# Filler matmuls on the tensor engine around the two scale-broadcast steps of a quantized FFN, with the waits that guard them

A Trainium2 kernel in raw Bass, reviewed for correctness before it was run.

## The reference

~~~python
import numpy as np
import jax
import jax.numpy as jnp
def _softmax(x, axis=-1):
    return jax.nn.softmax(x, axis=axis)
def _gelu(x):
    return jax.nn.gelu(x, approximate=True)
def _silu(x):
    return jax.nn.silu(x)
def _sigmoid(x):
    return jax.nn.sigmoid(x)
def _layernorm(x, axis=-1, eps=1e-05):
    m = jnp.mean(x, axis=axis, keepdims=True)
    v = jnp.var(x, axis=axis, keepdims=True)
    return (x - m) / jnp.sqrt(v + eps)
def _scatter_add(tgt, idx, src, axis=0):
    return tgt.at[idx].add(src)
def _segment_sum(src, seg, n):
    return jax.ops.segment_sum(src, seg, n)
kernel_name = 'mk_adaln_ffn_d1_seqx_r2_1dd338'
def setup_inputs(seed: int=0):
    np.random.seed(seed)
    _w = jnp.asarray
    def _rec_inputs():
        import jax
        import jax.numpy as jnp
        _rk = jax.random.key(seed)
        x = 0.000341 + 1 * jax.random.normal(jax.random.fold_in(_rk, 1), (4, 1024, 512), jnp.float32)
        _lenS = 1024 - jax.random.randint(jax.random.fold_in(_rk, 7), (4,), 0, max(1, 1024 // 4) + 1, jnp.int32)
        _lenS2 = 1024 - jax.random.randint(jax.random.fold_in(_rk, 8), (4,), 0, max(1, 1024 // 4) + 1, jnp.int32)
        cond_512 = -0.003599 + 1.01223 * jax.random.normal(jax.random.fold_in(_rk, 11), (4, 256), jnp.float32)
        return (x, cond_512)
    x, cond_512 = _rec_inputs()
    def _L0_cond_setup():
        import jax, jax.numpy as jnp
        import numpy as np
        B, L, D = (8, 1024, 512)
        key = jax.random.key(seed)
        k0, k1, k2, k3 = jax.random.split(key, 4)
        hidden0 = jax.random.normal(k0, (B, D // 2), dtype=jnp.float32)
        hidden1 = jax.random.normal(k1, (B, D // 2), dtype=jnp.float32)
        x = jax.random.normal(k2, (B, L, D), dtype=jnp.float32)
        W = jax.random.normal(k3, (3 * D, D), dtype=jnp.float32) * (1.0 / np.sqrt(3 * D))
        b = jnp.zeros((D,), dtype=jnp.float32)
        return {'hidden0': hidden0, 'hidden1': hidden1, 'x': x, 'W': W, 'b': b}
    _L0_cond_all = _L0_cond_setup()
    _L0_cond_in = {k: v for k, v in _L0_cond_all.items() if k in ('W', 'b')}
    del _L0_cond_all
    def _L0_ffn_setup():
        import jax, jax.numpy as jnp
        import numpy as np
        EPS = 1e-08
        def _ste(x, q):
            return x + jax.lax.stop_gradient(q - x)
        def quant_act_uint8(x):
            s = jax.lax.stop_gradient(jnp.maximum(jnp.max(x), EPS)) / 255.0
            q = jnp.clip(jnp.round(x / s), 0.0, 255.0) * s
            return (_ste(x, q), s)
        def quant_weight_int8_perchannel(w):
            s = jax.lax.stop_gradient(jnp.maximum(jnp.max(jnp.abs(w), axis=1, keepdims=True), EPS)) / 127.0
            q = jnp.clip(jnp.round(w / s), -128.0, 127.0) * s
            return (_ste(w, q), s[:, 0])
        def quant_bias_int32(b, s_in, s_w):
            s = jax.lax.stop_gradient(s_in * s_w)
            q = jnp.round(b / s) * s
            return _ste(b, q)
        def quant_linear(x, w, b):
            xq, s_in = quant_act_uint8(x)
            wq, s_w = quant_weight_int8_perchannel(w)
            bq = quant_bias_int32(b, s_in, s_w)
            return jnp.einsum('btd,fd->btf', xq, wq) + bq
        key = jax.random.key(seed)
        k1, k2, k3, k4, k5 = jax.random.split(key, 5)
        B, S, D, F = (4, 1024, 512, 2048)
        return {'x': jax.random.normal(k1, (B, S, D), dtype=jnp.float32), 'w1': jax.random.normal(k2, (F, D), dtype=jnp.float32) * (1.0 / np.sqrt(D)), 'b1': jax.random.normal(k3, (F,), dtype=jnp.float32) * 0.01, 'w2': jax.random.normal(k4, (D, F), dtype=jnp.float32) * (1.0 / np.sqrt(F)), 'b2': jax.random.normal(k5, (D,), dtype=jnp.float32) * 0.01}
    _L0_ffn_all = _L0_ffn_setup()
    _L0_ffn_in = {k: v for k, v in _L0_ffn_all.items() if k in ('w1', 'b1', 'w2', 'b2')}
    del _L0_ffn_all
    return {'x': x, 'cond_512': cond_512, 'L0_cond_W': _L0_cond_in['W'], 'L0_cond_b': _L0_cond_in['b'], 'L0_ffn_w1': _L0_ffn_in['w1'], 'L0_ffn_b1': _L0_ffn_in['b1'], 'L0_ffn_w2': _L0_ffn_in['w2'], 'L0_ffn_b2': _L0_ffn_in['b2']}
def reference(x, cond_512, L0_cond_W, L0_cond_b, L0_ffn_w1, L0_ffn_b1, L0_ffn_w2, L0_ffn_b2):
    import jax
    import jax.numpy as jnp
    def _L0_cond_ref(hidden0, hidden1, x, W, b):
        import jax, jax.numpy as jnp
        import numpy as np
        B, L, D = (8, 1024, 512)
        hidden = jnp.concatenate([hidden0, hidden1], axis=-1)
        x_mean = jnp.mean(x, axis=1, keepdims=True)
        ones_L = jnp.ones((1, L, 1), dtype=x.dtype)
        fused = jnp.concatenate([x, x_mean * ones_L, hidden[:, None, :] * ones_L], axis=-1)
        relation = jax.nn.relu(jnp.einsum('bld,do->blo', fused, W) + b)
        return relation
    def _L0_ffn_ref(x, w1, b1, w2, b2):
        import jax, jax.numpy as jnp
        import numpy as np
        EPS = 1e-08
        def _ste(x, q):
            return x + jax.lax.stop_gradient(q - x)
        def quant_act_uint8(x):
            s = jax.lax.stop_gradient(jnp.maximum(jnp.max(x), EPS)) / 255.0
            q = jnp.clip(jnp.round(x / s), 0.0, 255.0) * s
            return (_ste(x, q), s)
        def quant_weight_int8_perchannel(w):
            s = jax.lax.stop_gradient(jnp.maximum(jnp.max(jnp.abs(w), axis=1, keepdims=True), EPS)) / 127.0
            q = jnp.clip(jnp.round(w / s), -128.0, 127.0) * s
            return (_ste(w, q), s[:, 0])
        def quant_bias_int32(b, s_in, s_w):
            s = jax.lax.stop_gradient(s_in * s_w)
            q = jnp.round(b / s) * s
            return _ste(b, q)
        def quant_linear(x, w, b):
            xq, s_in = quant_act_uint8(x)
            wq, s_w = quant_weight_int8_perchannel(w)
            bq = quant_bias_int32(b, s_in, s_w)
            return jnp.einsum('btd,fd->btf', xq, wq) + bq
        h = jax.nn.relu(quant_linear(x, w1, b1))
        return quant_linear(h, w2, b2)
    x = x + _L0_ffn_ref(_L0_cond_ref(cond_512, cond_512, x, L0_cond_W, L0_cond_b), L0_ffn_w1, L0_ffn_b1, L0_ffn_w2, L0_ffn_b2)
    return x
_drawn_inputs = setup_inputs
def setup_inputs(seed=0):
    import zlib
    import numpy as np
    out = dict(_drawn_inputs(seed))
    spreads = {'L0_cond_b': (0.0, 0.1)}
    factors = {'L0_ffn_b1': 8.0, 'L0_ffn_b2': 6.253}
    for name, (base, spread) in spreads.items():
        noise = np.random.default_rng([zlib.crc32(name.encode()), seed]).standard_normal(out[name].shape)
        drawn = base * np.exp(spread * noise) if base else spread * noise
        out[name] = jnp.asarray(drawn.astype(out[name].dtype))
    for name, factor in factors.items():
        out[name] = (out[name] * factor).astype(out[name].dtype)
    return out
~~~

## The kernel before

This version passed the check below.

~~~python
from contextlib import ExitStack
import concourse.bass as bass
from concourse import mybir
ALU = mybir.AluOpType
ACT = mybir.ActivationFunctionType
AX = mybir.AxisListType
F32 = mybir.dt.float32
F32R = mybir.dt.float32r
BF16 = mybir.dt.bfloat16
I32 = mybir.dt.int32
I16 = mybir.dt.int16
I8 = mybir.dt.int8
U8 = mybir.dt.uint8
P = 128
TB = 512
EPS = 1e-8
LOWEST = -3.0e38
INT_EDGE = 2.0 ** 31
BANKS = 8
def adaln_quantized_ffn(nc, x, cond, cond_w, cond_b, w1, b1, w2, b2, out):
    B, S, D = x.shape
    C = cond.shape[1]
    F = w1.shape[0]
    T = B * S
    NB = T // TB
    KD = D // P
    FT = F // P
    TJ = TB // P
    KC = 2 * KD
    CK = C // P
    Q = P // 4
    SLOTS = NB // 2
    FQ = FT // 4
    WC = 4 * D
    HB = FT * TB
    assert S == 2 * TB and D == TB and F == WC and NB == 2 * B == 2 * KD and NB % 4 == 0
    x_blocks = x.rearrange("b s d -> (b s) d").rearrange("(n p j) d -> n p (j d)", p=P, j=TJ)
    out_blocks = out.rearrange("b s d -> (b s) d").rearrange("(n p j) d -> n p (j d)", p=P, j=TJ)
    cw_rows = cond_w.rearrange("(k p) o -> p k o", p=P)
    w1_chunks = w1.rearrange("(c j p) d -> c p j d", p=P, j=4)
    w2_chunks = w2.rearrange("(c p) f -> c p f", p=P)
    spill = nc.dram_tensor("hidden_spill", [SLOTS, P, HB], F32, kind="Internal").ap()
    with ExitStack() as ctx:
        def sb(name, shape, dt=F32, stack=ctx):
            return stack.enter_context(nc.sbuf_tensor(name, shape, dt))
        def sem(name):
            return ctx.enter_context(nc.semaphore(name))
        ident = sb("ident", [P, P])
        ident_bf = sb("ident_bf", [P, P], BF16)
        ones_row = sb("ones_row", [1, P])
        fold = sb("fold", [P, B])
        condb_col = sb("condb_col", [P, KD])
        b1_col = sb("b1_col", [P, FT])
        xsum = sb("xsum", [P, NB * KD])
        raw_max = sb("raw_max", [P, NB * KD])
        bias1 = sb("bias1", [P, KD, B])
        bias1_inv = sb("bias1_inv", [P, KD, B])
        top1 = sb("top1", [P, B, KD])
        col = sb("col", [P, 1])
        peak = sb("peak", [1, 1])
        s_in = sb("s_in", [P, 1])
        s_in_inv = sb("s_in_inv", [P, 1])
        wmax = sb("wmax", [P, 2, 4])
        winv = sb("winv", [P, 2, 4])
        sw1 = sb("sw1", [P, FT])
        sw2 = sb("sw2", [P, KD])
        s1 = sb("s1", [P, FT])
        s1_inv = sb("s1_inv", [P, FT])
        qb1 = sb("qb1", [P, FT])
        qb1_t = sb("qb1_t", [P, FT])
        qb1_i = sb("qb1_i", [P, FT], I32)
        hmax = sb("hmax", [P, FT])
        htop = sb("htop", [P, FT])
        s_h = sb("s_h", [P, 1])
        s_h_inv = sb("s_h_inv", [P, 1])
        s_quant = sb("s_quant", [P, FT])
        s2_b = sb("s2_b", [P, D])
        b2_b = sb("b2_b", [P, D])
        steps = sb("steps", [P, 2, 4, TB], I16)
        w1_t = sb("w1_t", [P, KD, F], BF16)
        w2_t = sb("w2_t", [P, FT, D], BF16)
        pool_r = sb("pool_r", [P, NB * 1024])
        pool_q = sb("pool_q", [P, 2 * WC])
        with ExitStack() as first:
            x_in = sb("x_in", [P, 2, TJ, D], F32, first)
            x_hi = sb("x_hi", [P, 2, KD, TB], F32R, first)
            x_lo = sb("x_lo", [P, 2, KD, TB], F32R, first)
            cw_hi = sb("cw_hi", [P, KD, D], F32R, first)
            cw_lo = sb("cw_lo", [P, KD, D], F32R, first)
        hidden = sb("hidden", [P, SLOTS * HB])
        raw = hidden[:, 2 * HB:4 * HB]
        cw_in = pool_r[:, 0:KD * D].rearrange("p (k o) -> p k o", k=KD)
        cw_rest = pool_r[:, KD * D:3 * KD * D].rearrange("p (k o) -> p k o", k=KC)
        w_steps = pool_r[:, 3 * KD * D:3 * KD * D + WC // 4].bitcast(I8)
        w_bf = pool_r[:, 3 * KD * D + WC // 4:3 * KD * D + WC // 4 + WC // 2].bitcast(BF16)
        rows = pool_r[:, 15 * WC // 4:4 * WC]
        cond_rows = rows[0:B, 0:C].rearrange("b (k p) -> b k p", k=CK)
        condb_rows = rows[0:KD, C:C + P]
        b1_rows = rows[0:FT, C + P:C + 2 * P]
        bias_in = rows[:, 0:(KD + CK) * Q].rearrange("p (k q) -> p k q", q=Q)
        act_q = pool_r[:, :].bitcast(BF16)
        x_res = pool_r
        w_in = pool_q[:, :].rearrange("p (b c) -> p b c", b=2)
        hid_q = [w1_t[:, :, :].rearrange("p k f -> p (k f)").rearrange("p (f t) -> p f t", t=TB),
                 pool_q[:, :].bitcast(BF16).rearrange("p (f t) -> p f t", t=TB)]
        bias_parts = steps[:, 0, 0:2, :].bitcast(F32).rearrange("p a b -> p (a b)")
        b2_tmp = steps[:, 1, 0:2, :].bitcast(F32).rearrange("p a b -> p (a b)")
        steps_u8 = steps[:, :, :, :].bitcast(U8).rearrange("p a b t -> p (a b t)")
        bank = [ctx.enter_context(nc.psum_tensor(f"bank{i}", [P, 512], F32)) for i in range(BANKS)]
        XT = bank[0:4]
        REL = bank[4:6]
        WT = [bank[6][:, :].bitcast(BF16), bank[7][:, :].bitcast(BF16)]
        x0_landed = sem("x0_landed")
        x_landed = [sem("x_landed0"), sem("x_landed1")]
        cw_landed = [sem(f"cw_landed{k}") for k in range(KD)]
        rest_landed = sem("rest_landed")
        rows_landed = sem("rows_landed")
        b2_landed = sem("b2_landed")
        w_landed = [sem("w_landed0"), sem("w_landed1")]
        zeroed = sem("zeroed")
        ident_ready = sem("ident_ready")
        dve_step = sem("dve_step")
        cols_turned = sem("cols_turned")
        cw_hi_ready = sem("cw_hi_ready")
        cw_lo_ready = sem("cw_lo_ready")
        x_turned = sem("x_turned")
        hi_ready = sem("hi_ready")
        lo_ready = sem("lo_ready")
        rel_done = sem("rel_done")
        rel_taken = sem("rel_taken")
        winv_ready = sem("winv_ready")
        sw_ready = sem("sw_ready")
        w_steps_ready = sem("w_steps_ready")
        w_bf_ready = sem("w_bf_ready")
        w_turned = sem("w_turned")
        w_taken = sem("w_taken")
        mean_ready = sem("mean_ready")
        bias_done = sem("bias_done")
        parts_ready = sem("parts_ready")
        top_ready = sem("top_ready")
        top_turned = sem("top_turned")
        peak_ready = sem("peak_ready")
        peak_spread = sem("peak_spread")
        s_in_ready = sem("s_in_ready")
        act_steps_ready = sem("act_steps_ready")
        first_act_ready = sem("first_act_ready")
        act_q_ready = sem("act_q_ready")
        sw2_spread = sem("sw2_spread")
        sw2_copied = sem("sw2_copied")
        h_done = sem("h_done")
        h_taken = sem("h_taken")
        spilled = [sem("spilled0"), sem("spilled1")]
        reloaded = [sem("reloaded0"), sem("reloaded1")]
        xres_landed = [sem("xres_landed0"), sem("xres_landed1")]
        s_quant_ready = sem("s_quant_ready")
        steps_ready = sem("steps_ready")
        first_hid_ready = sem("first_hid_ready")
        hid_ready = sem("hid_ready")
        y_done = sem("y_done")
        y_taken = sem("y_taken")
        sums_ready = sem("sums_ready")
        stored = [sem("stored0"), sem("stored1")]
        last_pieces = [(j, bank[TJ + j], slice(0, D)) for j in range(TJ - 1)]
        last_pieces += [(TJ - 1, bank[BANKS - 1], slice(0, D // 2)), (TJ - 1, bank[0], slice(D // 2, D))]
        block = ctx.enter_context(nc.Block())
        @block.sync
        def _(sp):
            def load_x(n, par):
                sp.dma_start(x_in[:, par, :, :].rearrange("p j d -> p (j d)"),
                             x_blocks[bass.ds(n, 1), :, :].rearrange("a p c -> (a p) c")
                             ).then_inc(x_landed[par], 16)
            def load_w(chunks, n, par):
                dst = w_in[:, par, :]
                src = chunks[bass.ds(n, 1)]
                if chunks is w1_chunks:
                    dst = dst.rearrange("p (j d) -> p j d", j=4)
                    src = src.rearrange("a p j d -> (a p) j d")
                else:
                    src = src.rearrange("a p f -> (a p) f")
                sp.dma_start(dst, src).then_inc(w_landed[par], 16)
            for par in range(2):
                sp.sem_inc(spilled[par], 16)
                sp.sem_inc(reloaded[par], 16)
            for h, landed in enumerate((x0_landed, x_landed[0])):
                half = slice(h * TJ // 2, (h + 1) * TJ // 2)
                sp.dma_start(x_in[:, 0, half, :].rearrange("p j d -> p (j d)"),
                             x_blocks[0, :, half.start * D:half.stop * D]).then_inc(landed, 16)
            for k in range(KD):
                sp.dma_start(cw_in[:, k, :], cw_rows[:, k, :]).then_inc(cw_landed[k], 16)
            load_x(1, 1)
            load_w(w1_chunks, 0, 0)
            load_w(w1_chunks, 1, 1)
            sp.dma_start(cw_rest, cw_rows[:, KD:3 * KD, :]).then_inc(rest_landed, 16)
            sp.dma_start(b2_b[:, :], b2.partition_broadcast(P)).then_inc(b2_landed, 16)
            for n in range(2):
                sp.wait_ge(x_turned, KD * (n + 1))
                load_x(n + 2, n)
                sp.wait_ge(w_steps_ready, 4 * (n + 1))
                load_w(w1_chunks, n + 2, n)
            with sp.Fori(1, 3) as it:
                for par in range(2):
                    n = 2 * it + par
                    sp.wait_ge(x_turned, KD * (n + 1))
                    load_x(n + 2, par)
                    sp.wait_ge(w_steps_ready, 4 * (n + 1))
                    load_w(w2_chunks, n - 2, par)
            with sp.Fori(0, SLOTS // 2) as it:
                for par in range(2):
                    n = 2 * it + par
                    sp.wait_ge(spilled[par], 16 + 16 * FQ * it)
                    for q in range(FQ):
                        sp.wait_ge(h_taken, BANKS + FT * n + 4 * (q + 1))
                        sp.dma_start(
                            spill[bass.ds(n, 1), :, q * 4 * TB:(q + 1) * 4 * TB].rearrange("a p c -> (a p) c"),
                            hidden[:, bass.ds(n * HB + q * 4 * TB, 4 * TB)]).then_inc(spilled[par], 16)
            for i in range(SLOTS):
                sp.wait_ge(h_done, FT * (2 * i + 2))
                sp.wait_ge(xres_landed[i % 2], 16 * (i // 2))
                sp.dma_start(x_res[:, i * WC:(i + 1) * WC], x_blocks[i + SLOTS]).then_inc(xres_landed[i % 2], 16)
            for par in range(2):
                sp.wait_ge(spilled[par], 16 + 16 * FQ * SLOTS // 2)
            def reload(n, it, par):
                sp.wait_ge(reloaded[par], 16 + 16 * FQ * it)
                for q in range(FQ):
                    sp.wait_ge(hid_ready, 2 + FQ * n + q + 1)
                    sp.dma_start(
                        hidden[:, bass.ds(n * HB + q * 4 * TB, 4 * TB)],
                        spill[bass.ds(n, 1), :, q * 4 * TB:(q + 1) * 4 * TB].rearrange("a p c -> (a p) c")
                    ).then_inc(reloaded[par], 16)
            def store(n, slot, blk, par):
                sp.wait_ge(y_taken, 2 + n + 1)
                sp.dma_start(out_blocks[bass.ds(blk, 1), :, :].rearrange("a p c -> (a p) c"),
                             x_res[:, bass.ds(slot * WC, WC)]).then_inc(stored[par], 16)
            with sp.Fori(0, SLOTS // 2) as it:
                for par in range(2):
                    reload(2 * it + par, it, par)
                for par in range(2):
                    n = 2 * it + par
                    store(n, n, n + SLOTS, par)
                    sp.wait_ge(stored[par], 16 * (it + 1))
                    sp.wait_ge(xres_landed[par], 16 * (SLOTS // 2 + it))
                    sp.dma_start(x_res[:, bass.ds(n * WC, WC)],
                                 x_blocks[bass.ds(n, 1), :, :].rearrange("a p c -> (a p) c")
                                 ).then_inc(xres_landed[par], 16)
            for n in range(SLOTS - 1):
                store(n + SLOTS, n, n, n % 2)
            n = SLOTS - 1
            for i, (j, _, cols) in enumerate(last_pieces):
                sp.wait_ge(y_taken, 2 + NB - 1 + i + 1)
                sp.dma_start(out_blocks[n, :, j * D + cols.start:j * D + cols.stop],
                             x_res[:, n * WC + j * D + cols.start:n * WC + j * D + cols.stop]
                             ).then_inc(stored[1], 16)
            sp.wait_ge(stored[0], 16 * SLOTS)
            sp.wait_ge(stored[1], 16 * (SLOTS - 1 + len(last_pieces)))
        @block.gpsimd
        def _(pool):
            pool.memset(ident[:, :], 0.0).then_inc(zeroed, 1)
            pool.memset(ident_bf[:, :], 0.0).then_inc(zeroed, 1)
            pool.wait_ge(zeroed, 2)
            for m in (ident, ident_bf):
                pool.affine_select(out=m[:, :], in_=m[:, :], compare_op=ALU.not_equal, fill=1.0, base=0,
                                   pattern=[[-1, P]], channel_multiplier=1).then_inc(ident_ready, 1)
        @block.tensor
        def _(pe):
            pe.sem_inc(w_turned, 1)
            pe.wait_ge(ident_ready, 2)
            def turn_x(n, it, par):
                pe.wait_ge(x_landed[par], 16 * (it + 1))
                for k in range(KD):
                    pe.wait_ge(lo_ready, KD * (n - 1) + k + 1)
                    for j in range(TJ):
                        mm = pe.transpose(XT[k][:, j * P:(j + 1) * P], x_in[:, par, j, k * P:(k + 1) * P],
                                          ident[:, :])
                    mm.then_inc(x_turned, 1)
            def relation(n, par, ot):
                pe.wait_ge(rel_taken, KD * n + ot + 1)
                for k in range(KD):
                    if ot == 0:
                        pe.wait_ge(lo_ready, KD * n + k + 1)
                        pe.wait_ge(cw_lo_ready, k + 1)
                    for m, (w, v) in enumerate(((cw_hi, x_hi), (cw_hi, x_lo), (cw_lo, x_hi))):
                        mm = pe.matmul(REL[ot % 2][:, :], w[:, k, ot * P:(ot + 1) * P], v[:, par, k, :],
                                       start=(k == 0 and m == 0), stop=(k == KD - 1 and m == 2))
                mm.then_inc(rel_done, 1)
            def turn_w(n, half):
                if half == 0:
                    pe.wait_ge(w_bf_ready, 1 + n + 1)
                pe.wait_ge(w_taken, 1 + 2 * n + half)
                for t in range(8):
                    c = (8 * half + t) * P
                    mm = pe.transpose(WT[half][:, t * P:(t + 1) * P], w_bf[:, c:c + P], ident_bf[:, :])
                mm.then_inc(w_turned, 1)
            for h, landed in enumerate((x0_landed, x_landed[0])):
                pe.wait_ge(landed, 16)
                for k in range(KD):
                    for j in range(h * TJ // 2, (h + 1) * TJ // 2):
                        mm = pe.transpose(XT[k][:, j * P:(j + 1) * P], x_in[:, 0, j, k * P:(k + 1) * P],
                                          ident[:, :])
                    if h == 1:
                        mm.then_inc(x_turned, 1)
            pe.wait_ge(rows_landed, 48)
            turned = bank[7]
            for k in range(CK):
                pe.transpose(turned[:, k * B:(k + 1) * B], cond_rows[:, k, :], ident[0:B, 0:B])
            pe.transpose(turned[:, 64:64 + KD], condb_rows, ident[0:KD, 0:KD])
            pe.transpose(turned[:, 128:128 + FT], b1_rows, ident[0:FT, 0:FT]).then_inc(cols_turned, 1)
            with pe.Fori(0, NB // 2 - 1) as it:
                for par in range(2):
                    n = 2 * it + par
                    relation(n, par, 0)
                    turn_x(n + 1, it + par, 1 - par)
                    for ot in range(1, KD):
                        relation(n, par, ot)
                    for half in range(2):
                        turn_w(n, half)
            n = NB - 2
            relation(n, 0, 0)
            turn_x(n + 1, NB // 2 - 1, 1)
            for ot in range(1, KD):
                relation(n, 0, ot)
            for half in range(2):
                turn_w(n, half)
            pe.wait_ge(mean_ready, 2)
            pe.wait_ge(lo_ready, KD * (NB - 1) + 1)
            pe.wait_ge(rest_landed, 16)
            for k in range(KC):
                v = bias_in[:, k if k < KD else KD + (k - KD) % CK, :]
                mm = pe.matmul(XT[0][(k % 4) * Q:(k % 4 + 1) * Q, :], v, cw_rest[:, k, :],
                               start=(k < 4), stop=(k >= KC - 4))
            mm.then_inc(bias_done, 1)
            n = NB - 1
            for ot in range(2):
                relation(n, 1, ot)
            pe.wait_ge(lo_ready, KD * NB)
            pe.wait_ge(parts_ready, 1)
            for k in range(KD):
                mm = pe.matmul(XT[3][:, k * B:(k + 1) * B], bias_parts[:, k * P:(k + 1) * P], fold[:, :],
                               start=True, stop=True)
            mm.then_inc(bias_done, 1)
            relation(n, 1, 2)
            for half in range(2):
                turn_w(n, half)
            pe.wait_ge(sw_ready, NB)
            for k in range(KD):
                mm = pe.matmul(XT[2][:, k * P:(k + 1) * P], sw2[:, k:k + 1].to_broadcast([P, P]),
                               ident[:, :], start=True, stop=True)
            mm.then_inc(sw2_spread, 1)
            relation(n, 1, KD - 1)
            def spread_peak(count):
                pe.wait_ge(top_ready, count)
                pe.transpose(XT[0][0:1, 0:P], col[:, :], ident[:, :]).then_inc(top_turned, 1)
                pe.wait_ge(peak_ready, count)
                pe.matmul(XT[1][:, 0:1], ones_row[:, :], peak[:, :], start=True, stop=True
                          ).then_inc(peak_spread, 1)
            spread_peak(1)
            pe.wait_ge(w_taken, 2 + 2 * NB)
            pe.wait_ge(sw2_copied, 1)
            def product1(n, ft):
                pe.wait_ge(h_taken, FT * n + ft + 1)
                for k in range(KD):
                    mm = pe.matmul(bank[ft % BANKS][:, :], w1_t[:, k, ft * P:(ft + 1) * P],
                                   act_q[:, bass.ds(n * (KD * TB) + k * TB, TB)],
                                   start=(k == 0), stop=(k == KD - 1))
                mm.then_inc(h_done, 1)
            pe.wait_ge(h_taken, BANKS)
            for k in range(KD):
                pe.wait_ge(first_act_ready, k + 1)
                for ft in range(BANKS):
                    mm = pe.matmul(bank[ft][:, :], w1_t[:, k, ft * P:(ft + 1) * P], act_q[:, k * TB:(k + 1) * TB],
                                   start=(k == 0), stop=(k == KD - 1))
                    if k == KD - 1:
                        mm.then_inc(h_done, 1)
            for ft in range(BANKS, FT):
                product1(0, ft)
            for blocks in ((1, SLOTS), (SLOTS, NB)):
                with pe.Fori(*blocks) as n:
                    pe.wait_ge(act_q_ready, 1 + n + 1)
                    for ft in range(FT):
                        product1(n, ft)
            spread_peak(2)
            pe.sem_inc(y_done, 1)
            def product2(n, par, tiles, first=False):
                for ft in range(FT):
                    if first and ft < 4:
                        pe.wait_ge(first_hid_ready, ft + 1)
                    elif ft % 4 == 0:
                        pe.wait_ge(hid_ready, 2 + FQ * n + ft // 4 + 1)
                    for j in tiles:
                        mm = pe.matmul(bank[TJ * par + j][:, :], hid_q[par][:, ft, j * P:(j + 1) * P],
                                       w2_t[:, ft, :], start=(ft == 0), stop=(ft == FT - 1))
                mm.then_inc(y_done, 1)
            for n in range(2):
                pe.wait_ge(y_taken, n + 1)
                product2(n, n, range(TJ), first=(n == 0))
            with pe.Fori(1, NB // 2 - 1) as it:
                for par in range(2):
                    pe.wait_ge(y_taken, 2 * it + par + 1)
                    product2(2 * it + par, par, range(TJ))
            pe.wait_ge(y_taken, NB - 2 + 1)
            product2(NB - 2, 0, range(TJ))
            pe.wait_ge(y_taken, NB - 1 + 1)
            for i, (j, y_bank, cols) in enumerate(last_pieces):
                if i == TJ:
                    pe.wait_ge(y_taken, NB + 1)
                for ft in range(FT):
                    if i == 0 and ft % 4 == 0:
                        pe.wait_ge(hid_ready, 2 + FQ * (NB - 1) + ft // 4 + 1)
                    mm = pe.matmul(y_bank[:, cols], hid_q[1][:, ft, j * P:(j + 1) * P], w2_t[:, ft, cols],
                                   start=(ft == 0), stop=(ft == FT - 1))
                mm.then_inc(y_done, 1)
        @block.scalar
        def _(act):
            def take_hi(n, par, chunks=range(KD)):
                for k in chunks:
                    act.wait_ge(x_turned, KD * n + k + 1)
                    act.activation(x_hi[:, par, k, :], XT[k][:, :], ACT.Copy,
                                   accum_out=xsum[:, bass.ds(n * KD + k, 1)]).then_inc(hi_ready, 1)
            def quantize_w(n, par, w2_rows):
                act.wait_ge(winv_ready, n + 1)
                act.wait_ge(w_bf_ready, 1 + n)
                for j in range(4):
                    act.activation(w_steps[:, j * D:(j + 1) * D], w_in[:, par, j * D:(j + 1) * D], ACT.Copy,
                                   scale=winv[:, par, 0 if w2_rows else j:1 if w2_rows else j + 1]).then_inc(w_steps_ready, 1)
            def take_w1(n, half):
                act.wait_ge(w_turned, 1 + 2 * n + half + 1)
                for j in range(2):
                    ft = 4 * n + 2 * half + j
                    ins = act.activation(
                        w1_t[:, :, bass.ds(ft * P, P)],
                        WT[half][:, j * KD * P:(j + 1) * KD * P].rearrange("p (k f) -> p k f", k=KD), ACT.Copy)
                ins.then_inc(w_taken, 1)
            def take_w2(n, half):
                act.wait_ge(w_turned, 1 + 2 * n + half + 1)
                act.activation(w2_t[:, 8 * half:8 * half + 8, bass.ds((n - KD) * P, P)],
                               WT[half][:, :].rearrange("p (f d) -> p f d", f=8), ACT.Copy
                               ).then_inc(w_taken, 1)
            act.dma_start(cond_rows, cond.rearrange("b (k p) -> b k p", p=P)).then_inc(rows_landed, 16)
            act.dma_start(condb_rows, cond_b.rearrange("(k p) -> k p", p=P)).then_inc(rows_landed, 16)
            act.dma_start(b1_rows, b1.rearrange("(k p) -> k p", p=P)).then_inc(rows_landed, 16)
            act.sem_inc(act_q_ready, 2)
            act.sem_inc(act_steps_ready, SLOTS + 1)
            for k in range(KD):
                take_hi(0, 0, [k])
                act.wait_ge(cw_landed[k], 16)
                act.activation(cw_hi[:, k, :], cw_in[:, k, :], ACT.Copy).then_inc(cw_hi_ready, 1)
            with act.Fori(0, KD // 2) as it:
                for par in range(2):
                    n = 2 * it + par
                    take_hi(n + 1, 1 - par)
                    quantize_w(n, par, False)
                    for half in range(2):
                        take_w1(n, half)
            for n in range(KD, NB):
                if n + 1 < NB:
                    take_hi(n + 1, (n + 1) % 2)
                quantize_w(n, n % 2, True)
                for half in range(2):
                    take_w2(n, half)
            act.wait_ge(sw2_spread, 1)
            act.activation(s2_b[:, :], XT[2][:, :], ACT.Copy).then_inc(sw2_copied, 1)
            act.wait_ge(s_in_ready, 1)
            act_steps = steps_u8[:, 0:KD * TB]
            def quantize_act(n, b):
                act.wait_ge(act_q_ready, 1 + n)
                for k in range(KD):
                    ins = act.activation(act_steps[:, k * TB:(k + 1) * TB],
                                         raw[:, bass.ds((n * KD + k) * TB, TB)], ACT.Identity,
                                         scale=s_in_inv[:, 0:1], bias=bias1_inv[:, k, bass.ds(b, 1)])
                ins.then_inc(act_steps_ready, 1)
                act.wait_ge(act_steps_ready, SLOTS + 1 + n + 1)
                act.activation(act_q[:, bass.ds(n * (KD * TB), KD * TB)], act_steps, ACT.Copy
                               ).then_inc(act_q_ready, 1)
            quantize_act(1, 0)
            with act.Fori(1, B) as b:
                for par in range(2):
                    quantize_act(2 * b + par, b)
            def quantize_hidden(n, slot, q):
                act.wait_ge(hid_ready, FQ * n + q + 1)
                for f in range(4):
                    ft = 4 * q + f
                    ins = act.activation(steps[:, q % 2, f, :], hidden[:, bass.ds(slot * HB + ft * TB, TB)],
                                         ACT.Copy, scale=s_quant[:, ft:ft + 1])
                ins.then_inc(steps_ready, 1)
            act.wait_ge(s_quant_ready, 1)
            act.sem_inc(steps_ready, 1)
            for q in range(1, FQ):
                quantize_hidden(0, 0, q)
            for q in range(FQ):
                quantize_hidden(1, 1, q)
            with act.Fori(2, SLOTS) as slot:
                for q in range(FQ):
                    quantize_hidden(slot, slot, q)
            with act.Fori(0, SLOTS // 2) as it:
                for par in range(2):
                    slot = 2 * it + par
                    act.wait_ge(reloaded[par], 16 + 16 * FQ * (it + 1))
                    for q in range(FQ):
                        quantize_hidden(SLOTS + slot, slot, q)
        @block.vector
        def _(dve):
            done = [0]
            def step(ins):
                done[0] += 1
                ins.then_inc(dve_step, 1)
                dve.wait_ge(dve_step, done[0])
            def mark(ins):
                done[0] += 1
                ins.then_inc(dve_step, 1)
                return done[0]
            def take_lo(n, par, chunks=range(KD)):
                for k in chunks:
                    dve.wait_ge(hi_ready, KD * n + k + 1)
                    dve.tensor_tensor(x_lo[:, par, k, :], XT[k][:, :], x_hi[:, par, k, :].bitcast(F32),
                                      ALU.subtract).then_inc(lo_ready, 1)
            def take_relation(n, ot):
                dve.wait_ge(rel_done, KD * n + ot + 1)
                dve.tensor_scalar(raw[:, bass.ds((n * KD + ot) * TB, TB)], REL[ot % 2][:, :], 1.0, None,
                                  ALU.mult, ALU.max, accum_out=raw_max[:, bass.ds(n * KD + ot, 1)]
                                  ).then_inc(rel_taken, 1)
            def scale_w(n, it, par, w2_rows):
                base = done[0] + 2 * n
                cols = 1 if w2_rows else 4
                dve.wait_ge(w_landed[par], 16 * (it + 1))
                dve.tensor_reduce(wmax[:, par, 0:cols], w_in[:, par, :].rearrange("p (j d) -> p j d", j=cols),
                                  AX.X, ALU.max, apply_absolute_value=True).then_inc(dve_step, 1)
                dve.wait_ge(dve_step, base + 1)
                dve.tensor_scalar(wmax[:, par, 0:cols], wmax[:, par, 0:cols], EPS, 1.0 / 127.0, ALU.max, ALU.mult
                                  ).then_inc(dve_step, 1)
                dve.wait_ge(dve_step, base + 2)
                dve.tensor_copy(sw2[:, bass.ds(n - KD, 1)] if w2_rows else sw1[:, bass.ds(4 * n, 4)],
                                wmax[:, par, 0:cols]).then_inc(sw_ready, 1)
                dve.reciprocal(winv[:, par, 0:cols], wmax[:, par, 0:cols]).then_inc(winv_ready, 1)
            def cast_w(n):
                dve.wait_ge(w_steps_ready, 4 * (n + 1))
                dve.wait_ge(w_turned, 1 + 2 * n)
                dve.tensor_copy(w_bf, w_steps).then_inc(w_bf_ready, 1)
            step(dve.memset(ones_row[:, :], 1.0))
            step(dve.memset(hmax[:, :], LOWEST))
            step(dve.memset(raw_max[:, :], LOWEST))
            dve.sem_inc(rel_taken, 2)
            dve.sem_inc(w_bf_ready, 1)
            for k in range(KD):
                take_lo(0, 0, [k])
                dve.wait_ge(cw_landed[k], 16)
                dve.wait_ge(cw_hi_ready, k + 1)
                dve.tensor_tensor(cw_lo[:, k, :], cw_in[:, k, :], cw_hi[:, k, :].bitcast(F32), ALU.subtract
                                  ).then_inc(cw_lo_ready, 1)
            dve.wait_ge(ident_ready, 1)
            step(dve.tensor_reduce(fold[:, :], ident[:, :].rearrange("p (g q) -> p q g", q=Q)[:, 0:B, :],
                                   AX.X, ALU.add))
            dve.wait_ge(cols_turned, 1)
            step(dve.memset(rows[:, 0:(KD + CK) * Q], 0.0))
            step(dve.tensor_copy(bias_in[:, KD:KD + CK, 0:B],
                                 bank[7][:, 0:CK * B].rearrange("p (k b) -> p k b", k=CK)))
            step(dve.tensor_copy(condb_col[:, :], bank[7][:, 64:64 + KD]))
            dve.tensor_copy(b1_col[:, :], bank[7][:, 128:128 + FT]).then_inc(w_taken, 2)
            def phase1_block(n, it, par, w2_rows, last):
                if last:
                    scale_w(n, it, par, w2_rows)
                    dve.wait_ge(bias_done, 1)
                    dve.tensor_copy(bias_parts, XT[0][:, :]).then_inc(parts_ready, 1)
                    take_relation(n, 0)
                else:
                    take_relation(n, 0)
                    scale_w(n, it, par, w2_rows)
                    take_lo(n + 1, 1 - par)
                take_relation(n, 1)
                if last:
                    cast_w(n)
                    done[0] += 2 * NB
                    dve.wait_ge(bias_done, 2)
                    for k in range(KD):
                        ins = dve.tensor_scalar(bias1[:, k, :], XT[3][:, k * B:(k + 1) * B],
                                                condb_col[:, k:k + 1], None, ALU.add)
                    step(ins)
                take_relation(n, 2)
                if not last:
                    cast_w(n)
                else:
                    dve.wait_ge(rel_taken, 2 + NB * KD - 1)
                    step(dve.tensor_tensor(top1[:, :, :], by_batch[:, 0], by_batch[:, 1], ALU.max))
                    step(dve.tensor_tensor(top1[:, :, :], top1[:, :, :],
                                           bias1[:, :, :].rearrange("p k b -> p b k"), ALU.add))
                    step(dve.tensor_reduce(col[:, :], top1[:, :, :], AX.XY, ALU.max))
                take_relation(n, 3)
            by_batch = raw_max[:, :].rearrange("p (b h k) -> p h b k", h=2, k=KD)
            with dve.Fori(0, KD // 2) as it:
                for par in range(2):
                    phase1_block(2 * it + par, it, par, False, False)
            for n in range(KD, NB - 1):
                phase1_block(n, n // 2, n % 2, True, False)
            halves = xsum[:, :].rearrange("p (b h k) -> p h k b", h=2, k=KD)
            dve.wait_ge(hi_ready, NB * KD)
            dve.tensor_tensor(bias_in[:, 0:KD, 0:B], halves[:, 0], halves[:, 1], ALU.add).then_inc(mean_ready, 1)
            dve.wait_ge(mean_ready, 1)
            dve.tensor_scalar(bias_in[:, 0:KD, 0:B], bias_in[:, 0:KD, 0:B], 1.0 / S, None, ALU.mult
                              ).then_inc(mean_ready, 1)
            phase1_block(NB - 1, NB // 2 - 1, 1, True, True)
            def scale_of(count, scale, inverse):
                dve.wait_ge(top_turned, count)
                row = XT[0][0:1, 0:P]
                dve.tensor_scalar(row, row, 1.0 / 255.0, EPS / 255.0, ALU.mult, ALU.max, accum_out=peak[:, :]
                                  ).then_inc(peak_ready, 1)
                dve.wait_ge(peak_spread, count)
                inverted = mark(dve.reciprocal(inverse[:, :], XT[1][:, 0:1]))
                copied = mark(dve.tensor_copy(scale[:, :], XT[1][:, 0:1]))
                return inverted, copied
            n = NB - 1
            dve.wait_ge(rel_taken, 2 + NB * KD)
            dve.tensor_scalar(col[:, :], raw_max[:, NB * KD - 1:NB * KD], bias1[:, KD - 1, B - 1:B], col[:, 0:1],
                              ALU.add, ALU.max).then_inc(top_ready, 1)
            _, copied = scale_of(1, s_in, s_in_inv)
            dve.wait_ge(dve_step, copied)
            dve.sem_inc(h_taken, BANKS)
            quantized = []
            for k in range(KD + 1):
                if k < KD:
                    quantized.append(mark(dve.tensor_scalar(
                        steps[:, 1, k, :], raw[:, k * TB:(k + 1) * TB], bias1[:, k, 0:1], s_in_inv[:, 0:1],
                        ALU.add, ALU.mult)))
                if k == 0:
                    dve.tensor_scalar(bias1_inv[:, :, :], bias1[:, :, :], s_in_inv[:, 0:1], None, ALU.mult
                                      ).then_inc(s_in_ready, 1)
                if k > 0:
                    dve.wait_ge(dve_step, quantized[k - 1])
                    dve.tensor_scalar(act_q[:, (k - 1) * TB:k * TB], steps[:, 1, k - 1, :], 0.0, 255.0,
                                      ALU.max, ALU.min).then_inc(first_act_ready, 1)
            dve.sem_inc(act_steps_ready, 1)
            def rounded(value, as_int, kept):
                step(dve.tensor_copy(as_int, value))
                step(dve.tensor_scalar(kept, value, -INT_EDGE, INT_EDGE, ALU.max, ALU.min))
                step(dve.tensor_tensor(value, value, kept, ALU.subtract))
                step(dve.tensor_tensor(value, value, as_int, ALU.add))
            step(dve.tensor_scalar(s1[:, :], sw1[:, :], s_in[:, 0:1], None, ALU.mult))
            step(dve.reciprocal(s1_inv[:, :], s1[:, :]))
            step(dve.tensor_tensor(qb1[:, :], b1_col[:, :], s1_inv[:, :], ALU.mult))
            rounded(qb1[:, :], qb1_i[:, :], qb1_t[:, :])
            def take_h(n, slot, spill_wait):
                if spill_wait is None:
                    dve.wait_ge(act_steps_ready, 1 + SLOTS * slot)
                else:
                    dve.wait_ge(*spill_wait)
                dve.wait_ge(h_taken, BANKS + FT * n)
                for ft in range(FT):
                    dve.wait_ge(h_done, FT * n + ft + 1)
                    dve.tensor_scalar(hidden[:, bass.ds(slot * HB + ft * TB, TB)], bank[ft % BANKS][:, :],
                                      qb1[:, ft:ft + 1], hmax[:, ft:ft + 1], ALU.add, ALU.max,
                                      accum_out=hmax[:, ft:ft + 1]).then_inc(h_taken, 1)
            with dve.Fori(0, SLOTS) as slot:
                take_h(slot, slot, None)
            dve.wait_ge(b2_landed, 16)
            dve.wait_ge(sw2_copied, 1)
            step(dve.reciprocal(b2_tmp, s2_b[:, :]))
            step(dve.tensor_tensor(b2_b[:, :], b2_b[:, :], b2_tmp, ALU.mult))
            with dve.Fori(0, SLOTS // 2) as it:
                for par in range(2):
                    slot = 2 * it + par
                    take_h(SLOTS + slot, slot, (spilled[par], 16 + 16 * FQ * (it + 1)))
            dve.wait_ge(h_taken, BANKS + FT * NB)
            step(dve.tensor_tensor(htop[:, :], hmax[:, :], s1[:, :], ALU.mult))
            dve.tensor_reduce(col[:, :], htop[:, :], AX.X, ALU.max).then_inc(top_ready, 1)
            inverted, copied = scale_of(2, s_h, s_h_inv)
            dve.sem_inc(hid_ready, 2)
            dve.wait_ge(dve_step, inverted)
            dve.tensor_scalar(s_quant[:, :], s1[:, :], s_h_inv[:, 0:1], None, ALU.mult
                              ).then_inc(s_quant_ready, 1)
            dve.wait_ge(s_quant_ready, 1)
            def cast_hidden(n, q, par):
                dve.wait_ge(steps_ready, FQ * n + q + 1)
                if q == 0:
                    dve.wait_ge(y_done, n)
                dve.tensor_scalar(hid_q[par][:, 4 * q:4 * q + 4, :], steps[:, q % 2, :, :], 0.0, 255.0,
                                  ALU.max, ALU.min).then_inc(hid_ready, 1)
            def finish_last():
                n = NB - 1
                base = (SLOTS - 1) * WC
                dve.wait_ge(xres_landed[1], 16 * SLOTS)
                for j in range(TJ):
                    xs = x_res[:, base + j * D:base + (j + 1) * D]
                    dve.tensor_tensor(xs, xs, b2_b[:, :], ALU.add).then_inc(sums_ready, 1)
                for i, (j, y_bank, cols) in enumerate(last_pieces):
                    y, xs = y_bank[:, cols], x_res[:, base + j * D + cols.start:base + j * D + cols.stop]
                    dve.wait_ge(y_done, n + 2 + i)
                    dve.tensor_tensor(y, y, s2_b[:, cols], ALU.mult).then_inc(sums_ready, 1)
                    dve.wait_ge(sums_ready, 2 * TJ * n + TJ + i + 1)
                    dve.tensor_tensor(xs, xs, y, ALU.add).then_inc(y_taken, 1)
            def finish(n, par, slot, landed):
                xs = [x_res[:, bass.ds(slot * WC + j * D, D)] for j in range(TJ)]
                ys = [bank[TJ * par + j][:, :] for j in range(TJ)]
                dve.wait_ge(xres_landed[par], landed)
                for j in range(TJ):
                    dve.tensor_tensor(xs[j], xs[j], b2_b[:, :], ALU.add).then_inc(sums_ready, 1)
                dve.wait_ge(y_done, n + 2)
                for j in range(TJ):
                    dve.tensor_tensor(ys[j], ys[j], s2_b[:, :], ALU.mult).then_inc(sums_ready, 1)
                for j in range(TJ):
                    dve.wait_ge(sums_ready, 2 * TJ * n + TJ + j + 1)
                    ins = dve.tensor_tensor(xs[j], xs[j], ys[j], ALU.add)
                ins.then_inc(y_taken, 1)
            dve.sem_inc(y_taken, 1)
            quantized = []
            for f in range(4 + 1):
                if f < 4:
                    quantized.append(mark(dve.tensor_scalar(
                        steps[:, 0, f, :], hidden[:, f * TB:(f + 1) * TB], s_quant[:, f:f + 1], None, ALU.mult)))
                if f > 0:
                    dve.wait_ge(dve_step, quantized[f - 1])
                    dve.tensor_scalar(hid_q[0][:, f - 1, :], steps[:, 0, f - 1, :], 0.0, 255.0,
                                      ALU.max, ALU.min).then_inc(first_hid_ready, 1)
            dve.wait_ge(first_hid_ready, 4)
            dve.sem_inc(hid_ready, 1)
            dve.wait_ge(dve_step, copied)
            step(dve.tensor_scalar(s2_b[:, :], s2_b[:, :], s_h[:, 0:1], None, ALU.mult))
            step(dve.tensor_scalar(b2_b[:, :], b2_b[:, :], s_h_inv[:, 0:1], None, ALU.mult))
            cast_hidden(0, 1, 0)
            rounded(b2_b[:, :], bank[4][:, :].bitcast(I32), bank[5][:, :])
            cast_hidden(0, 2, 0)
            step(dve.tensor_tensor(b2_b[:, :], b2_b[:, :], s2_b[:, :], ALU.mult))
            dve.sem_inc(y_taken, 1)
            cast_hidden(0, 3, 0)
            with dve.Fori(0, SLOTS // 2) as it:
                for par in range(2):
                    n = 2 * it + par
                    for q in range(FQ):
                        cast_hidden(n + 1, q, 1 - par)
                    finish(n, par, n, 16 * (it + 1))
            for slot in range(SLOTS - 1):
                n = SLOTS + slot
                for q in range(FQ):
                    cast_hidden(n + 1, q, (n + 1) % 2)
                finish(n, n % 2, slot, 16 * (SLOTS // 2 + slot // 2 + 1))
            finish_last()
    return nc
_INS = ['x', 'cond_512', 'L0_cond_W', 'L0_cond_b', 'L0_ffn_w1', 'L0_ffn_b1', 'L0_ffn_w2', 'L0_ffn_b2']
def kernel(**inputs):
    import numpy as _np
    import concourse.bacc as _bacc
    from concourse import mybir as _mybir
    from concourse.bass_utils import run_bass_kernel_spmd as _run
    nc = _bacc.Bacc("TRN2", target_bir_lowering=False, num_devices=1, dynamic_dma_scratch_size=1024)
    arrays, args = {}, []
    for name in _INS:
        a = _np.ascontiguousarray(inputs[name])
        arrays[f"in_{name}_dram"] = a
        args.append(nc.dram_tensor(f"in_{name}_dram", a.shape, _mybir.dt.from_np(a.dtype), kind="ExternalInput").ap())
    shape = inputs['x'].shape
    args.append(nc.dram_tensor("out_dram", shape, _mybir.dt.float32, kind="ExternalOutput").ap())
    adaln_quantized_ffn(nc, *args)
    r = _run(nc, [arrays], core_ids=[0])
    return r.results[0]["out_dram"]
~~~

## The change

The tensor engine goes idle at the two points where the global activation maximum is reduced, turned and broadcast, and an idle array falls back to half clock. The change fills these gaps with throwaway bf16 products of `ident_bf` and `w2_t[:, 0, :]` into `bank[4]`, six before the transpose, two between transpose and broadcast, and eight after. Waits on `rel_taken`, `w_taken` and `h_taken` make sure the bank has been drained and `w2_t` is complete before the first filler product. The results of the filler products are never read.

~~~diff
--- before.py
+++ after.py
@@ -345,16 +345,23 @@
                 mm = pe.matmul(XT[2][:, k * P:(k + 1) * P], sw2[:, k:k + 1].to_broadcast([P, P]),
                                ident[:, :], start=True, stop=True)
             mm.then_inc(sw2_spread, 1)
             relation(n, 1, KD - 1)
+            def keep_warm(products):
+                for _ in range(products):
+                    pe.matmul(bank[4][:, :], ident_bf[:, :], w2_t[:, 0, :], start=True, stop=True)
             def spread_peak(count):
+                keep_warm(6)
                 pe.wait_ge(top_ready, count)
                 pe.transpose(XT[0][0:1, 0:P], col[:, :], ident[:, :]).then_inc(top_turned, 1)
+                keep_warm(2)
                 pe.wait_ge(peak_ready, count)
                 pe.matmul(XT[1][:, 0:1], ones_row[:, :], peak[:, :], start=True, stop=True
                           ).then_inc(peak_spread, 1)
+                keep_warm(8)
+            pe.wait_ge(rel_taken, 2 + NB * KD - 1)
+            pe.wait_ge(w_taken, 2 + 2 * NB)
             spread_peak(1)
-            pe.wait_ge(w_taken, 2 + 2 * NB)
             pe.wait_ge(sw2_copied, 1)
             def product1(n, ft):
                 pe.wait_ge(h_taken, FT * n + ft + 1)
                 for k in range(KD):
@@ -376,8 +383,9 @@
                 with pe.Fori(*blocks) as n:
                     pe.wait_ge(act_q_ready, 1 + n + 1)
                     for ft in range(FT):
                         product1(n, ft)
+            pe.wait_ge(h_taken, FT * (NB - 1) + BANKS + 13)
             spread_peak(2)
             pe.sem_inc(y_done, 1)
             def product2(n, par, tiles, first=False):
                 for ft in range(FT):
~~~

## The check

The check is the build for the chip, then a run in the instruction-level simulator with its race detector on. The run must end, and the outputs must be finite and agree with the reference within bounds. The ways it can end:

A. it passes
B. a data race: two accesses to the same memory (SBUF, PSUM or DRAM) that nothing orders, a PSUM bank conflict among them
C. a semaphore race: a wait that different increments can meet, or an increment or clear that is not ordered with a wait and can change what the wait sees
D. deadlock or hang: instructions wait on each other for ever, whether the build finds the cycle, the simulator stops, or the run times out
E. NaN or inf turns up in an output or on the way
F. wrong values: finite, but they differ from the reference by more than the check allows
G. a read of memory that was never written or still holds another tile's data, or an access out of bounds
H. the build refuses the kernel: no space, an operand or instruction that the hardware rules do not allow, or a check of the builder such as low-precision accumulation
I. the chip stops the program with an error

## The review, before the run

The only new memory traffic is `pe.matmul(bank[4][:, :], ident_bf[:, :], w2_t[:, 0, :], start=True, stop=True)`. The review therefore follows every other user of `bank[4]`, `w2_t` and `ident_bf` around both calls. Sizes are NB=8, KD=4, FT=16, BANKS=8, SLOTS=4, TJ=4.

**Operands.** `w2_t` is written by `take_w2`, and 2 + 2*NB = 18 is the final value of `w_taken`: 2 with the `b1_col` copy, then two for each of eight chunks. That wait now precedes the first filler product. Nothing aliases `w2_t`; the region reused for `hid_q[0]` is `w1_t`. `ident_bf` is covered by `ident_ready` at 2. A 128x128 by 128x512 bf16 product fits one fp32 bank.

**First call, before.** `REL` is `bank[4:6]`, and `relation(n, 1, 2)` is the last relation to use `bank[4]`. Its reader is the 31st `take_relation`. The wait is `rel_taken` ≥ 2 + 32 - 1 = 33, which is 2 + 31, so that read is finished. The vector engine may still read `bank[5]`, which is another bank.

**First call, after.** The next access to `bank[4]` is `product1`, on the same engine and in order, with `start=True`. The vector engine next reads `bank[4]` in `take_h`, behind `h_done`. The roundings of `qb1` use SBUF scratch. This is safe.

**Second call, before.** The wait is 112 + 8 + 13 = 133. It is met when ft 0 to 12 of block 7 are taken, and 12 % 8 = 4, so `bank[4]` is drained. The final value is 136, so the wait can be met. The vector engine's remaining reads are in banks 5, 6 and 7.

**Second call, after.** This is the place that deserves the least trust. `keep_warm(8)` follows the matmul that increments `peak_spread`, and none of the eight increments anything. The vector engine proceeds from `dve.wait_ge(peak_spread, count)`, which proves only that the broadcast matmul finished.

It later runs `rounded(b2_b[:, :], bank[4][:, :].bitcast(I32), bank[5][:, :])`. That call writes `bank[4]` as integer scratch and reads it back two steps later.

The vector engine's waits between those two points are:
- `dve_step`, `s_quant_ready` and `first_hid_ready`, which are its own increments.
- `steps_ready`, from the scalar engine. That engine depends only on `s_quant_ready` and `hid_ready`, both from the vector engine.

The first tensor-engine signal after the filler products is `pe.sem_inc(y_done, 1)`. The first vector wait on `y_done` is in `cast_hidden(1, 0, 1)`, inside the loop after the rounding. `cast_hidden(0, 1, 0)` has q = 1 and skips it. `y_taken` runs the other way, and its increment behind the rounding protects `product2` on block 1.

So eight tensor-engine writes and a vector write plus read share `bank[4]` with no order between them. Before the change, the last tensor-engine use of that bank was ft = 12, which the vector engine had itself evacuated.

In time, the eight products take about 8 × 216 ns ≈ 1.7 µs warm. The vector engine first has eight 512-column operations and several smaller ones to do. The values would probably come out right, but a detector that follows semaphore order should report the pair. The Trainium skill's PSUM page says that semaphores must guard PSUM by bank and quadrant, and that overlapping accesses from two engines are an error.

**Other checks.**
- Deadlock: the moved `w_taken` wait needs `cast_w(7)`, `turn_w(7)` and `take_w2(7)`, none of which needs `top_ready`. The `rel_taken` value needs `bias_done` 2, issued earlier. Safe.
- Semaphore counts: no increment was added, and each new wait is on a monotone count whose final value reaches it. Safe.
- Transpose and broadcast outputs: they are in `bank[0]` and `bank[1]`, untouched by the filler products. Safe.
- Consecutive filler products overwrite one another in order on one engine. Safe.
- Numerics: the filler products are finite and unread unless the race is lost.

Chances: A 8%, B 86%, C 1%, D 1%, E 0.5%, F 1.5%, G 0.5%, H 1%, I 0.5%.

Forecast: B

## The result

The version failed with a data race.

~~~text
PsumBankConflict: PSUM bank conflict (core 0): DVE WRITE(bank4) and the earlier PE WRITE(bank4) both use PSUM bank 4, partitions 0-31, and nothing orders them: the earlier instruction is PE instruction #1208 and engine DVE is only synchronized with PE instructions through #1200. Two engines may not access one 2048-byte PSUM bank within the same 32-partition quadrant at the same time, reads included and whether or not their bytes overlap (here partitions 0-127 on PE and 0-127 on DVE): the bank is one single-ported RAM per partition and the hardware does not arbitrate. On trn2 the NEFF runs to completion and NRT reports TRAINIUM_NC_ERROR_TYPE_PSUM_COLLISION (NRT_EXEC_COMPLETED_WITH_ERR, code 1004), a colliding read can return corrupted data and a colliding Activation or DVE write is mostly dropped; measured for every pairing of a PE write, an Activation read or write and a DVE read or write in one block, clean across quadrants and across banks. Order the two with a semaphore wait, or put them on different banks. (neuron-cc's scheduler fences such pairs, in a pass concourse does not run; Tile serializes the accesses to each PSUM bank.)
Prior Instruction I-1382 :  PE Matmult out=[dt.float32@bank4_set:[[512, 128], [1, 512]]] in=[dt.bfloat16@w2_t_set:[[8192, 128], [1, 512]], dt.bfloat16@ident_bf_set:[[128, 128], [1, 128]]] start_tensor_calc=True stop_tensor_calc=True tile_size=(128, 128) tile_position=(0, 0) 
Current Instruction I-3684 : DVE TensorCopy out=[dt.int32@bank4_set:[[512, 128], [1, 512]]] in=[dt.float32@b2_b_set:[[512, 128], [1, 512]]]  update:S[dve_step]++1
~~~

## The repair

A later version passed the same check. Against the failing version:

~~~diff
--- before.py
+++ after.py
@@ -348,7 +348,7 @@
             relation(n, 1, KD - 1)
             def keep_warm(products):
                 for _ in range(products):
-                    pe.matmul(bank[4][:, :], ident_bf[:, :], w2_t[:, 0, :], start=True, stop=True)
+                    pe.matmul(bank[2][:, :], ident_bf[:, :], w2_t[:, 0, :], start=True, stop=True)
             def spread_peak(count):
                 keep_warm(6)
                 pe.wait_ge(top_ready, count)
@@ -358,7 +358,7 @@
                 pe.matmul(XT[1][:, 0:1], ones_row[:, :], peak[:, :], start=True, stop=True
                           ).then_inc(peak_spread, 1)
                 keep_warm(8)
-            pe.wait_ge(rel_taken, 2 + NB * KD - 1)
+            pe.wait_ge(sw2_copied, 1)
             pe.wait_ge(w_taken, 2 + 2 * NB)
             spread_peak(1)
             pe.wait_ge(sw2_copied, 1)
@@ -384,7 +384,7 @@
                     pe.wait_ge(act_q_ready, 1 + n + 1)
                     for ft in range(FT):
                         product1(n, ft)
-            pe.wait_ge(h_taken, FT * (NB - 1) + BANKS + 13)
+            pe.wait_ge(h_taken, FT * (NB - 1) + BANKS + 11)
             spread_peak(2)
             pe.sem_inc(y_done, 1)
             def product2(n, par, tiles, first=False):
~~~

## Which parts matter

Each of these was run through the same check:

- only the part of the repair at lines 351 to 351 (from `pe.matmul(bank[4][:, :], ident_bf[:, :], w2_t[:, 0, :], start=True, st`) of the failing version: failed with a data race ("PsumBankConflict: PSUM bank conflict (core 0): PE WRITE(bank2) and the earlier Activation READ(bank2) both use PSUM bank 2, partitions 0-31, and nothing orders them: the earlier instruction is Activation instruction #96 and engine PE is only synchronized with Activation instructions through #95. Two engines may not access one 2048-byte PSUM bank within the same 32-partition quadrant at the same time, reads included and whether or not their bytes overlap (here partitions 0-127 on Activation and 0-127 on PE): the bank is one single-ported RAM per partition")
- only the part of the repair at lines 361 to 361 (from `pe.wait_ge(rel_taken, 2 + NB * KD - 1)`) of the failing version: failed with a data race ("PsumBankConflict: PSUM bank conflict (core 0): PE WRITE(bank4) and the earlier DVE READ(bank4) both use PSUM bank 4, partitions 0-31, and nothing orders them: the earlier instruction is DVE instruction #122 and engine PE is only synchronized with DVE instructions through #117. Two engines may not access one 2048-byte PSUM bank within the same 32-partition quadrant at the same time, reads included and whether or not their bytes overlap (here partitions 0-127 on DVE and 0-127 on PE): the bank is one single-ported RAM per partition and the hardware does not")
- only the part of the repair at lines 387 to 387 (from `pe.wait_ge(h_taken, FT * (NB - 1) + BANKS + 13)`) of the failing version: failed with a data race ("PsumBankConflict: PSUM bank conflict (core 0): DVE READ(bank4) and the earlier PE WRITE(bank4) both use PSUM bank 4, partitions 0-31, and nothing orders them: the earlier instruction is PE instruction #1196 and engine DVE is only synchronized with PE instructions through #1178. Two engines may not access one 2048-byte PSUM bank within the same 32-partition quadrant at the same time, reads included and whether or not their bytes overlap (here partitions 0-127 on PE and 0-127 on DVE): the bank is one single-ported RAM per partition and the hardware does no")
- the repair without its part at lines 351 to 351 (from `pe.matmul(bank[4][:, :], ident_bf[:, :], w2_t[:, 0, :], start=True, st`) of the failing version: failed with a data race ("PsumBankConflict: PSUM bank conflict (core 0): PE WRITE(bank4) and the earlier DVE READ(bank4) both use PSUM bank 4, partitions 0-31, and nothing orders them: the earlier instruction is DVE instruction #122 and engine PE is only synchronized with DVE instructions through #117. Two engines may not access one 2048-byte PSUM bank within the same 32-partition quadrant at the same time, reads included and whether or not their bytes overlap (here partitions 0-127 on DVE and 0-127 on PE): the bank is one single-ported RAM per partition and the hardware does not")
- the repair without its part at lines 361 to 361 (from `pe.wait_ge(rel_taken, 2 + NB * KD - 1)`) of the failing version: failed with a data race ("PsumBankConflict: PSUM bank conflict (core 0): PE WRITE(bank2) and the earlier Activation READ(bank2) both use PSUM bank 2, partitions 0-31, and nothing orders them: the earlier instruction is Activation instruction #96 and engine PE is only synchronized with Activation instructions through #95. Two engines may not access one 2048-byte PSUM bank within the same 32-partition quadrant at the same time, reads included and whether or not their bytes overlap (here partitions 0-127 on Activation and 0-127 on PE): the bank is one single-ported RAM per partition")
- the repair without its part at lines 387 to 387 (from `pe.wait_ge(h_taken, FT * (NB - 1) + BANKS + 13)`) of the failing version: passed the check

## Why

The fault lies between two places. One is the last line of `spread_peak`, `keep_warm(8)`. The other is the rounding of the second bias, `rounded(b2_b[:, :], bank[4][:, :].bitcast(I32), bank[5][:, :])`. Each filler product writes all of `bank[4]`. The first step of `rounded` is `dve.tensor_copy(as_int, value)`, which writes the same bank as integer scratch. That is the reported instruction: a DVE TensorCopy from `b2_b_set` to `bank4_set` as int32.

In `spread_peak(2)` the broadcast matmul increments `peak_spread`, and the eight filler products follow it with no increment of their own. The vector engine's last wait on the tensor engine before the rounding is `dve.wait_ge(peak_spread, count)`. The later waits, on `dve_step`, `s_quant_ready`, `first_hid_ready` and `steps_ready`, lead back only to the vector and scalar engines. `cast_hidden(0, 1, 0)` skips the `y_done` wait because q is 1.

The numbers agree. DVE is synchronized through PE #1200 and the conflicting write is #1208, exactly eight later. So #1200 fits the broadcast matmul and #1208 the last filler product.

The repair cures the race by moving the filler products to `bank[2]`.
- After the second call, the vector engine first touches that bank in `finish(0, ...)`, behind `dve.wait_ge(y_done, n + 2)`. That value needs the last matmul of `product2(0, ...)`, which comes later on the tensor engine than the fillers.
- After the first call, the first block's matmul loop, the one that waits on `first_act_ready`, overwrites `bank[2]` on the same engine, and `take_h` reads it behind `h_done`.

The bank line and the new `sw2_copied` wait are needed together.
- The bank line alone failed on `bank2` against an Activation READ. The code's match is `act.activation(s2_b[:, :], XT[2][:, :], ACT.Copy)`, which reads the scale spread in `bank[2]`. That copy increments `sw2_copied`, so the wait must come before the first filler.
- The `sw2_copied` wait in place of `rel_taken`, with the fillers still on `bank[4]`, failed on an earlier DVE READ of that bank. This fits the last relation read there, `take_relation(n, 2)`. The original `rel_taken` wait was therefore doing its job for `bank[4]`, and it becomes needless once the bank changes.

The third line has nothing to do with the fault: the repair without it passed. The value 133 covers ft 0 to 12 of the last block. The value 131 covers ft 0 to 10, enough for `bank[2]` because 10 % 8 = 2. It only lets the fillers start earlier. Applied alone, with `bank[4]`, it removes the cover for ft 12 and races. In that run DVE was synchronized through #1178. Counting back from #1200 over 1 broadcast, 2 fillers, 1 transpose, 6 fillers and 12 matmuls of ft 13 to 15 gives #1178 as the last matmul of ft 12.

Another cure would be an increment on the last filler and a vector wait before `rounded` (not run). No run shows whether the two engines' accesses overlap in time, or whether the values would have been wrong.

## On a chip

By the Trainium skill's PSUM page, an overlap would raise a collision error (status 1004) and mostly drop the vector engine's write, so the rounded bias could be corrupted. Whether the overlap would happen is not shown: the code gives the vector engine a good deal of work between `peak_spread` and the rounding, and eight filler products may well be finished by then.

## The review in hindsight

The forecast was right, and the cause is the one the tool reported. The deciding step was to ask what a completed wait proves: `peak_spread` "proves only that the broadcast matmul finished". From there every vector wait up to `rounded` was listed, and none was found to lead back to the fillers. The review also noticed that `cast_hidden(0, 1, 0)` skips the `y_done` wait, which could easily have been taken for the missing order.

Its clearance of the `bank[4]` guards before each call is borne out. The run that replaced the `rel_taken` wait and the run that lowered the `h_taken` value both raced on `bank[4]`.

Some flaws are small and do not touch the forecast. The read of `bank[4]` in `rounded` comes three steps after the write, not two, and the first products after the first call come from the loop on `first_act_ready`, not from `product1`. The timing remark counts "eight 512-column operations and several smaller ones" before the rounding. It leaves out the scalings of `s2_b` and `b2_b`, 512 columns each, and the four-tile cast in `cast_hidden(0, 1, 0)`. The margin in time is larger than stated.

## What to carry to other kernels

When instructions are added behind one that carries a semaphore increment, that increment says nothing about them. Find the next access by another engine to whatever they write, and check that some wait before it needs an increment that cannot come until they have finished, such as one carried by the last of them. A bare `sem_inc` behind them, like `pe.sem_inc(y_done, 1)` here, should not be counted: the Trainium skill's PSUM page says that a sequencer instruction waits for earlier instructions to be dispatched, not to complete. Results that nobody reads still occupy their PSUM bank, so check both sides: who used the bank last, and who uses it next, scratch uses of an idle bank included. Moving such work to another bank moves both obligations: here the new bank needed a different wait in front.
